# Second PSUM buffer for the pair sums in the last quad of the neighbour-max phase

A Trainium2 kernel in raw Bass, reviewed for correctness before it was run.

## The reference

~~~python
import numpy as np
import jax
import jax.numpy as jnp
def _softmax(x, axis=-1):
    return jax.nn.softmax(x, axis=axis)
def _gelu(x):
    return jax.nn.gelu(x, approximate=True)
def _silu(x):
    return jax.nn.silu(x)
def _sigmoid(x):
    return jax.nn.sigmoid(x)
def _layernorm(x, axis=-1, eps=1e-5):
    m = jnp.mean(x, axis=axis, keepdims=True)
    v = jnp.var(x, axis=axis, keepdims=True)
    return (x - m) / jnp.sqrt(v + eps)
def _scatter_add(tgt, idx, src, axis=0):
    return tgt.at[idx].add(src)
def _segment_sum(src, seg, n):
    return jax.ops.segment_sum(src, seg, n)
kernel_name = 'mk_adj_resnorm_d4_adj_128_d11013'
def setup_inputs(seed: int = 0):
    np.random.seed(seed)
    _w = jnp.asarray
    def _rec_inputs():
        import jax
        import jax.numpy as jnp
        _gk = jax.random.key(seed)
        x = -0.000929 + 1 * jax.random.normal(jax.random.fold_in(_gk, 1), (8192, 128), jnp.float32)
        _a = jax.random.bernoulli(jax.random.fold_in(_gk, 2), 0.00195312, (8192, 8192))
        _a = jnp.logical_or(_a, jnp.swapaxes(_a, -1, -2))
        _a = jnp.logical_or(_a, jnp.eye(8192, dtype=bool))
        adj = _a.astype(jnp.int32)
        return x, adj
    x, adj = _rec_inputs()
    def _L0_gnn_setup():
        import jax
        import jax.numpy as jnp
        import numpy as np
        from jax import lax
        N = 8192
        F = 128
        CHUNK = 64
        key = jax.random.key(seed)
        kx, ka = jax.random.split(key)
        X = jax.random.normal(kx, (N, F), dtype=jnp.float32)
        adj = jax.random.randint(ka, (N, N), 0, 2, dtype=jnp.int32)
        return {'X': X, 'adj': adj}
    _L0_gnn_all = _L0_gnn_setup()
    _L0_gnn_in = {k: v for k, v in _L0_gnn_all.items() if k in ()}
    del _L0_gnn_all
    def _L1_gnn_setup():
        import jax, jax.numpy as jnp
        import numpy as np
        N = 8192
        IN = 128
        OUT = 128
        THR = 0.0001
        ALPHA = 0.2
        NEG = -1000000000.0
        key = jax.random.key(seed)
        k1, k2, k3, k4 = jax.random.split(key, 4)
        inp = jax.random.normal(k1, (N, IN), jnp.float32)
        W = jax.random.normal(k2, (IN, OUT), jnp.float32) * (1.414 * np.sqrt(2.0 / (IN + OUT)))
        a = jax.random.normal(k3, (2 * OUT, 1), jnp.float32) * (1.414 * np.sqrt(2.0 / (2 * OUT + 1)))
        adj = jax.random.randint(k4, (N, N), 0, 2, jnp.int32)
        return {'input': inp, 'W': W, 'a': a, 'adj': adj, 'M': N}
    _L1_gnn_all = _L1_gnn_setup()
    _L1_gnn_in = {k: v for k, v in _L1_gnn_all.items() if k in ('W', 'a', )}
    del _L1_gnn_all
    def _L2_gnn_setup():
        import jax, jax.numpy as jnp
        import numpy as np
        N = 8192
        IN_F = 128
        OUT_F = 128
        ALPHA = 0.2
        NEG_FILL = -9000000000000000.0
        key = jax.random.key(seed)
        k_adj, k_h, k_w, k_a = jax.random.split(key, 4)
        adj = jax.random.randint(k_adj, (N, N), 0, 2, dtype=jnp.int32)
        h = jax.random.normal(k_h, (N, IN_F), dtype=jnp.float32)
        W = jax.random.normal(k_w, (IN_F, OUT_F), dtype=jnp.float32) * (2.0 / (IN_F + OUT_F)) ** 0.5
        a = jax.random.normal(k_a, (2 * OUT_F, 1), dtype=jnp.float32) * (2.0 / (2 * OUT_F + 1)) ** 0.5
        return {'adj': adj, 'h': h, 'W': W, 'a': a}
    _L2_gnn_all = _L2_gnn_setup()
    _L2_gnn_in = {k: v for k, v in _L2_gnn_all.items() if k in ('W', 'a', )}
    del _L2_gnn_all
    def _L3_gnn_setup():
        import jax, jax.numpy as jnp
        import numpy as np
        NEG_INF = -1000000000.0
        key = jax.random.key(seed)
        k1, k2, k3, k4 = jax.random.split(key, 4)
        N, Fin, Fout = (8192, 128, 128)
        h = jax.random.normal(k1, (N, Fin), dtype=jnp.float32)
        adj = jax.random.randint(k2, (N, N), 0, 2, dtype=jnp.int32)
        W = jax.random.normal(k3, (Fin, Fout), dtype=jnp.float32) * (1.0 / np.sqrt(Fin))
        a = jax.random.normal(k4, (2 * Fout,), dtype=jnp.float32) * (1.0 / np.sqrt(2 * Fout))
        return {'h': h, 'adj': adj, 'W': W, 'a': a}
    _L3_gnn_all = _L3_gnn_setup()
    _L3_gnn_in = {k: v for k, v in _L3_gnn_all.items() if k in ('W', 'a', )}
    del _L3_gnn_all
    return {
        "x": x,
        "adj": adj,
        "L1_gnn_W": _L1_gnn_in["W"],
        "L1_gnn_a": _L1_gnn_in["a"],
        "L2_gnn_W": _L2_gnn_in["W"],
        "L2_gnn_a": _L2_gnn_in["a"],
        "L3_gnn_W": _L3_gnn_in["W"],
        "L3_gnn_a": _L3_gnn_in["a"],
    }
def reference(x, adj, L1_gnn_W, L1_gnn_a, L2_gnn_W, L2_gnn_a, L3_gnn_W, L3_gnn_a):
    import jax
    import jax.numpy as jnp
    def _L0_gnn_ref(X, adj):
        import jax
        import jax.numpy as jnp
        import numpy as np
        from jax import lax
        N = 8192
        F = 128
        CHUNK = 64
        neg = jnp.finfo(X.dtype).min
        mask = adj != 0
        n, f = X.shape
        def body(_, mrows):
            vals = jnp.max(jnp.where(mrows[:, :, None], X[None, :, :], neg), axis=1)
            has_nbr = jnp.any(mrows, axis=1)
            return (None, jnp.where(has_nbr[:, None], vals, jnp.zeros((), X.dtype)))
        _, out = lax.scan(body, None, mask.reshape(n // CHUNK, CHUNK, n))
        return out.reshape(n, f)
    def _L1_gnn_ref(input, W, a, adj, M):
        import jax, jax.numpy as jnp
        import numpy as np
        N = 8192
        IN = 128
        OUT = 128
        THR = 0.0001
        ALPHA = 0.2
        NEG = -1000000000.0
        h = input @ W
        a_src = a[:OUT, 0]
        a_dst = a[OUT:, 0]
        e = jax.nn.leaky_relu((h[:M] @ a_src)[:, None] + (h @ a_dst)[None, :], negative_slope=ALPHA)
        valid = (adj[:M] > 0) & (h.sum(axis=1) != 0)[None, :]
        att = jax.nn.softmax(jnp.where(valid, e, NEG), axis=1)
        att = jnp.where(valid, att, 0.0)
        L = valid.sum(axis=1).astype(h.dtype)
        top = att.max(axis=1)
        attention = jnp.where(att >= THR, att, 0.0) * L[:, None]
        attention = jnp.where((top > THR)[:, None], attention, 0.0)
        h_prime = attention @ h
        return jax.nn.elu(h[:M] + h_prime)
    def _L2_gnn_ref(adj, h, W, a):
        import jax, jax.numpy as jnp
        import numpy as np
        N = 8192
        IN_F = 128
        OUT_F = 128
        ALPHA = 0.2
        NEG_FILL = -9000000000000000.0
        Wh = h @ W
        Wh1 = Wh @ a[:OUT_F, :]
        Wh2 = Wh @ a[OUT_F:, :]
        e = jax.nn.leaky_relu(Wh1 + Wh2.T, ALPHA)
        attention = jnp.where(adj > 0, e, jnp.float32(NEG_FILL))
        attention = jax.nn.softmax(attention, axis=1)
        h_prime = attention @ Wh
        return jax.nn.elu(h_prime)
    def _L3_gnn_ref(h, adj, W, a):
        import jax, jax.numpy as jnp
        import numpy as np
        NEG_INF = -1000000000.0
        Fout = W.shape[1]
        Wh = h @ W
        a1, a2 = (a[:Fout], a[Fout:])
        s_key = Wh @ a1
        s_qry = Wh @ a2
        e = jax.nn.leaky_relu(s_qry[:, None] + s_key[None, :], negative_slope=0.2)
        scores = jnp.where(adj > 0, e, jnp.float32(NEG_INF))
        attention = jax.nn.softmax(scores, axis=1)
        h_prime = attention @ Wh
        return jax.nn.elu(h_prime)
    x = _layernorm(x + _L0_gnn_ref(x, adj), axis=-1)
    x = _layernorm(x + _L1_gnn_ref(x, L1_gnn_W, L1_gnn_a, adj, 8192), axis=-1)
    x = _layernorm(x + _L2_gnn_ref(adj, x, L2_gnn_W, L2_gnn_a), axis=-1)
    x = _layernorm(x + _L3_gnn_ref(x, adj, L3_gnn_W, L3_gnn_a), axis=-1)
    return x
_drawn_inputs = setup_inputs
def setup_inputs(seed=0):
    import zlib
    import numpy as np
    out = dict(_drawn_inputs(seed))
    spreads = {}
    factors = {}
    for name, (base, spread) in spreads.items():
        noise = np.random.default_rng([zlib.crc32(name.encode()), seed]).standard_normal(out[name].shape)
        drawn = base * np.exp(spread * noise) if base else spread * noise
        out[name] = jnp.asarray(drawn.astype(out[name].dtype))
    for name, factor in factors.items():
        out[name] = (out[name] * factor).astype(out[name].dtype)
    return out
~~~

## The kernel before

This version passed the check below.

Parts that the change does not touch are left out, as marked.

~~~python
from contextlib import ExitStack
import concourse.bass as bass
from concourse import mybir
F32 = mybir.dt.float32
BF16 = mybir.dt.bfloat16
FP8 = mybir.dt.float8e4
I32 = mybir.dt.int32
U32 = mybir.dt.uint32
U8 = mybir.dt.uint8
U16 = mybir.dt.uint16
ALU = mybir.AluOpType
ACT = mybir.ActivationFunctionType
AXX = mybir.AxisListType.X
P = 128
N = 8192
F = 128
T = N // P
WORD = 16
WPG = P // WORD
COLS = 2 * WPG
NW = N // WORD
EXPONENT = 0x7F800000
MORE = 8
DEEP = 4
SLOTS = 24
SIZES = (12, 3, 2, 2, 5)
GROUPS = len(SIZES)
FIRST = [sum(SIZES[:g]) for g in range(GROUPS)]
SURE = 2
HALF = SLOTS // 2
LATER = 2
SRT = (SLOTS + 7) // 8 * 8
CI = 512
NC = N // CI
TC = CI // P
STORE_AT = (0, 1, 3, 5)
STORES = TC * len(STORE_AT)
TRB = 8
PIECES = 4
PW = N // PIECES
HT = PW // P // TRB
COUNT_AT = {2: (0, 1), 3: (2,), 4: (3,), 5: (4,), 6: (5,), 7: (6, 7)}
BIG = 3.0e38
EPS = 1e-5
THR = 1e-4
TINY = 1e-30
QJ = T // 4
SPREAD_AT = 51
THETA_AT = 56
RATIO_AT = 8
CHAIN = 2
LN_EXP = "natural_log_exp_and_others"
STEPS_SET = "sigmoid_and_others"
WR = 8
AR = 4
AHEAD_AT = 1
LAG = 4
STEEP = 2.0 ** 30
EXPO_AT = 50
XW_AT = 36
NORM = 8
BEHIND = 4
GXP = 8
# ... lines 64 to 67 left out
SPARE = []
SEMS = []
class Phase:
# ... lines 71 to 75 left out
    def take(self, name):
        self.all.append(self.nc.alloc_semaphore(name=name))
# ... lines 78 to 111 left out
def neighbour_max(nc, x, adj, mask_t, x_ext, nm, deg, consts):
    ident_b, ident, powers, code_no, firsts, found, due = consts
    with ExitStack() as ctx:
        sb = lambda n, s, d: ctx.enter_context(nc.sbuf_tensor(n, s, d))
        sem = SEMS[0]
        adjb = sb("adjb", [P, PIECES, PW], I32)
        stage = sb("stage", [P, 2, T, CI], FP8)
        lone = sb("lone", [P, 2, 2, CI], FP8)
        top = sb("top", [P, 2, CI], F32)
        merged = sb("merged", [P, CI], F32)
        ring = sb("ring", [P, SLOTS, F], F32)
        xs = sb("xs", [P, 3, T, F], BF16)
        codes = sb("codes", [P, NW], F32)
        keys = sb("keys", [P, NW + (DEEP - 1) * MORE], F32)
        many = sb("many", [P, MORE], F32)
        many_no = sb("many_no", [P, MORE], I32)
        many_high = sb("many_high", [P, DEEP - 1, MORE], F32)
        srt = sb("srt", [P, SRT], F32)
        bit = sb("bit", [P, SRT], I32)
        base = sb("base", [P, SRT], I32)
        pad = sb("pad", [P, SRT], F32)
        junk = sb("junk", [P, T], F32)
        idx = sb("idx", [P, 2, SRT], U32)
        need = sb("need", [P, 2, 4], BF16)
        need_i = sb("need_i", [1, 2, 4], I32)
        missed = sb("missed", [P, 1], F32)
        missed_all = sb("missed_all", [P, 1], F32)
        flag = sb("flag", [P, 1], I32)
        ones = sb("ones", [P, 1], BF16)
        tp = [ctx.enter_context(nc.psum_tensor(f"tp{i}", [P, TRB, P], BF16)) for i in range(2)]
        tally = ctx.enter_context(nc.psum_tensor("tally", [P, T, COLS], F32))
        first_ps = ctx.enter_context(nc.psum_tensor("first_ps", [P, 2, CI], F32))
        sums = ctx.enter_context(nc.psum_tensor("sums", [P, 2, CI], F32))
        cnt, code_ps, before = tally[:, :, COLS - 1], tally[:, :, 0:WPG], tally[:, :, WPG:COLS - 1]
        turned_ps = tp[1][:, :, :].rearrange("p a b -> p (a b)").bitcast(F32)
        need_ps = tp[1][0:1, 0, 0:8].bitcast(F32)
        high = keys[:, 0:NW]
        low_half = adjb[:, :, :].bitcast(BF16).rearrange("p h (n two) -> p h n two", two=2)[:, :, :, 0]
        x_in = sem("x_in")
        x_copied = sem("x_copied")
        split = sem("split")
        low_ready = sem("low_ready")
        low_in = sem("low_in")
        adj_in = [sem(f"adj_in{h}") for h in range(PIECES)]
        transposed = sem("transposed")
        evacuated = sem("evacuated")
        stage_out = [sem("stage_out0"), sem("stage_out1")]
        counted = sem("counted")
        cnt_used = sem("cnt_used")
        first_made = sem("first_made")
        lone_made = sem("lone_made")
        need_made = sem("need_made")
        need_summed = sem("need_summed")
        need_in = sem("need_in")
        sums_ready = sem("sums_ready")
        sums_used = sem("sums_used")
        top_turned = sem("top_turned")
        top_merged = sem("top_merged")
        top_used = sem("top_used")
        dve_step = sem("dve_step")
        side_step = sem("side_step")
        ring_step = sem("ring_step")
        idx_ready = sem("idx_ready")
        upper_free = sem("upper_free")
        lower_free = sem("lower_free")
# ... lines 177 to 188 left out
        block = ctx.enter_context(nc.Block())
        lim = xs[:, :, :, :].rearrange("p k t f -> p (k t f)").bitcast(F32)[:, 0:N]
        FJ = 32
        xb = stage[:, 0, :, :].rearrange("p a b -> p (a b)").bitcast(F32)[:, 0:FJ * F]
# ... lines 193 to 215 left out
        def _(pool):
            pool.dma_start(x_ext[0:N, :], x).then_inc(x_copied, 16)
            pool.wait_ge(low_ready, 1)
            pool.dma_start(x_ext[N:N + 1, :], top[0:1, 0, 0:F]).then_inc(low_in, 16)
            pool.wait_ge(x_copied, 16)
            pool.wait_ge(low_in, 16)
# ... lines 222 to 260 left out
            with pool.Fori(0, T // 2 - 1) as it:
                tile(it * 2, 0)
                tile(it * 2 + 1, 1)
            tile(T - 2, 0, False)
            tile(T - 1, 1, False)
            report()
            pool.wait_ge(missed_ready, 1)
            nc.gpsimd.partition_all_reduce(missed_all[:, :], missed[:, :], P, bass.bass_isa.ReduceOp.max).then_inc(missed_shared, 1)
        @block.scalar
        def _(act):
            act.sem_inc(evacuated, 2)
            def lone_pair(p, b):
                hold(act, first_made, p + 1)
                nc.scalar.activation(lone[:, b, :, :], first_ps[:, :, :], ACT.Relu, saturate=False).then_inc(lone_made, 1)
            def phase(t, q, k, turn=True, needs=True, pairs=None, quad=None):
                for e in range(8):
                    if turn:
                        if k == 0 and e == 0:
                            if quad > 0:
                                act.wait_ge(stage_out[q], quad * STORES * 16)
                        hold(act, transposed, t * 8 + e + 1)
                        nc.scalar.activation(stage[:, q, e * TRB:(e + 1) * TRB, k * P:(k + 1) * P],
                                             tp[e % 2][:, :, :].bitcast(U16), ACT.Sign, saturate=False).then_inc(evacuated, 1)
                    if e == 0 and needs:
                        hold(act, need_summed, t - 1)
                        nc.scalar.activation(need_i[0:1, k % 2, :], need_ps, ACT.Copy).then_inc(need_in, 1)
                    if pairs is not None and e + 1 in pairs[1]:
                        lone_pair(pairs[0] + e + 1, (e + 1) % 2)
                    if e in STORE_AT and t >= TC:
                        store(t // TC - 1, k * len(STORE_AT) + STORE_AT.index(e))
            def store(quad, piece):
                if piece == 0:
                    act.wait_ge(evacuated, 2 + (quad + 1) * TC * 8)
                g = T // STORES
                rows = mask_t[quad, :, piece * g * CI:(piece + 1) * g * CI]
                act.dma_start(rows, stage[:, quad % 2, piece * g:(piece + 1) * g, :].rearrange("p a b -> p (a b)").bitcast(U8)).then_inc(stage_out[quad % 2], 16)
            for k in range(TC):
                phase(k, 0, k, needs=k >= 2, pairs=(-8, {8}) if k == TC - 1 else None, quad=0)
            for k in range(TC):
                phase(TC + k, 1, k, pairs=(8 * k, set(range(1, 9))), quad=0)
            for it in range(1, NC // 2):
                for q in range(2):
                    for k in range(TC):
                        phase((it * 2 + q) * TC + k, q, k, pairs=((it * 2 + q - 1) * 32 + 8 * k, set(range(1, 9))), quad=it)
            for k in range(TC):
                phase(T + k, 0, k, turn=False, needs=k < 2, pairs=((NC - 1) * 32 + 8 * k, set(range(1, 9 if k < TC - 1 else 8))))
            for q in range(2):
                act.wait_ge(stage_out[q], NC // 2 * STORES * 16)
        @block.tensor
        def _(pe):
            pe.wait_ge(split, 5)
            def turn(t, e):
                if e % HT == 0:
                    hold(pe, adj_in[e // HT], (t + 1) * 16)
                pe.wait_ge(evacuated, t * 8 + e + 1)
                for i in range(TRB):
                    j = (e * TRB + i) * P
                    last = nc.tensor.transpose(tp[e % 2][:, i, :], low_half[:, j // PW, j % PW:j % PW + P], ident_b[:, :])
                last.then_inc(transposed, 1)
            def rows_in_need(s, k, turns):
                hold(pe, evacuated, (s + 2) * 8 + 2 if turns else T * 8 + 2)
                hold(pe, need_made, s + 1)
                nc.tensor.matmul(need_ps, ones[:, :], need[:, k % 2, :], start=True, stop=True).then_inc(need_summed, 1)
            def count(q, k, e):
                for g in range(e * TRB, (e + 1) * TRB):
                    last = nc.tensor.matmul(tally[:, g, :], stage[:, q, g, k * P:(k + 1) * P], powers[:, :], start=True, stop=True)
                return last
            def firsts_of(p, q, n):
                hold(pe, lone_made, p)
                for a in range(2):
                    last = nc.tensor.matmul(first_ps[:, a, :], firsts[:, :], stage[:, q, 2 * n + a, :], start=True, stop=True)
                last.then_inc(first_made, 1)
            def sum_pair(p, b, n):
                hold(pe, lone_made, p + 1)
                hold(pe, sums_used, p + 1)
                for a in range(2):
                    for part_ in range(3):
                        last = nc.tensor.matmul(sums[:, a, :], xs[:, part_, 2 * n + a, :], lone[:, b, a, :], start=(part_ == 0), stop=(part_ == 2))
                last.then_inc(sums_ready, 1)
            def turn_top(quad):
                hold(pe, top_merged, quad + 1)
                for k in range(TC):
                    last = nc.tensor.transpose(turned_ps[:, k * P:(k + 1) * P], merged[:, k * P:(k + 1) * P], ident[:, :])
                last.then_inc(top_turned, 1)
            def phase(t, q, k, turns=True, needs=True, quad=None, tops=True):
                for e in range(8):
                    if turns:
                        if e == 1 and needs:
                            hold(pe, need_in, t - 1)
                        if e == 1 and k == 0 and quad is not None and tops:
                            hold(pe, top_used, quad)
                        turn(t, e)
                    if e == 0 and needs:
                        rows_in_need(t - 2, k, turns)
                    n = 8 * k + e
                    if quad is not None:
                        p = quad * 32 + n
                        if k == 0 and e == 0 and tops:
                            firsts_of(p + 1, 1 - q, n + 1)
                            sum_pair(p, n % 2, n)
                            hold(pe, evacuated, t * 8 + 2 if turns else T * 8 + 2)
                            if needs:
                                hold(pe, need_in, t - 1)
                            turn_top(quad - 1)
                        else:
                            if n + 1 < 32:
                                firsts_of(p + 1, 1 - q, n + 1)
                            elif turns:
                                firsts_of(p + 1, q, 0)
                            sum_pair(p, n % 2, n)
                    elif k == TC - 1 and e == 7:
                        hold(pe, evacuated, t * 8 + 8 + 2)
                        for a in range(2):
                            last = nc.tensor.matmul(first_ps[:, a, :], firsts[:, :], stage[:, q, a, :], start=True, stop=True)
                        last.then_inc(first_made, 1)
                    if turns and e >= 2:
                        if e == 2:
                            hold(pe, cnt_used, t + 1)
                        hold(pe, evacuated, t * 8 + COUNT_AT[e][-1] + 1 + 2)
                        for block_ in COUNT_AT[e]:
                            last = count(q, k, block_)
                        if e == 7:
                            last.then_inc(counted, 1)
            for k in range(TC):
                phase(k, 0, k, needs=k >= 2)
            for k in range(TC):
                phase(TC + k, 1, k, quad=0, tops=False)
            for it in range(1, NC // 2):
                for q in range(2):
                    for k in range(TC):
                        phase((it * 2 + q) * TC + k, q, k, quad=it * 2 + q - 1)
            for k in range(TC):
                phase(T + k, 0, k, turns=False, needs=k < 2, quad=NC - 1)
            turn_top(NC - 1)
        @block.vector
        def _(dve):
            dve.sem_inc(sums_used, 1)
            dve.sem_inc(cnt_used, 1)
            steps = Steps(dve, dve_step)
            side = Steps(dve, side_step)
            tree = Steps(dve, ring_step)
            nc.vector.memset(top[0:1, 0, 0:F], -BIG).then_inc(low_ready, 1)
            steps.do(nc.vector.memset(ones[:, :], 1.0))
            steps.do(nc.vector.memset(need[:, :, :], 0.0))
            dve.wait_ge(x_in, 16)
            for k in range(3):
                nc.vector.tensor_copy(xs[:, k, :, :], nm[:, :, :]).then_inc(split, 1)
                dve.wait_ge(split, 2 * k + 1)
                if k < 2:
                    nc.vector.tensor_tensor(out=nm[:, :, :], in0=nm[:, :, :], in1=xs[:, k, :, :], op=ALU.subtract).then_inc(split, 1)
                    dve.wait_ge(split, 2 * k + 2)
            dve.wait_ge(low_in, 16)
            def pair(p, n):
                hold(dve, sums_ready, p + 1)
                if n == 0:
                    nc.vector.tensor_copy(top[:, :, :], sums[:, :, :]).then_inc(sums_used, 1)
                else:
                    nc.vector.tensor_tensor(out=top[:, :, :], in0=top[:, :, :], in1=sums[:, :, :], op=ALU.max).then_inc(sums_used, 1)
            def larger(to, first, second, number):
                tree.settle()
                return nc.vector.tensor_tensor(out=ring[:, to:to + number, :], in0=ring[:, first:first + number, :],
                                               in1=ring[:, second:second + number, :], op=ALU.max)
            def into(s, first, second):
                tree.settle()
                one = lambda i: nm[:, bass.ds(s, 1), :] if i is None else ring[:, i:i + 1, :]
                return nc.vector.tensor_tensor(out=nm[:, bass.ds(s, 1), :], in0=one(first), in1=one(second), op=ALU.max)
            def merge(quad):
                hold(dve, sums_used, (quad + 1) * (T // 2) + 1)
                nc.vector.tensor_tensor(out=merged[:, :], in0=top[:, 0, :], in1=top[:, 1, :], op=ALU.max).then_inc(top_merged, 1)
            def take_top(quad):
                hold(dve, top_turned, quad + 1)
                tiles = nm[:, bass.ds(quad * TC, TC), :].rearrange("p k f -> p (k f)")
                nc.vector.tensor_tensor(out=tiles, in0=tiles, in1=turned_ps, op=ALU.max).then_inc(top_used, 1)
            def phase(t, k, extracts=True, finishes=True, quad=None, tops=True):
                s = t - 1
                old = t - 3
                h = HALF
                tops = tops and quad is not None and k == 0
                def bits(ap):
                    return ap.bitcast(I32)
                def step(e):
                    if quad is not None:
                        pair(quad * 32 + 8 * k + e, 8 * k + e)
                x, y = codes[:, :], many[:, :]
                by_group = lambda ap: ap.rearrange("p (g w) -> p g w", w=WPG)
                if tops:
                    merge(quad - 1)
                if finishes:
                    hold(dve, gathered, (old + 1) * 16 * SIZES[0])
                    larger(0, 0, h // 2, h // 2).then_inc(upper_free, 1)
                if extracts:
                    hold(dve, counted, s + 1)
                    steps.did(nc.vector.tensor_scalar(bits(by_group(high)), bits(code_ps), EXPONENT, None, ALU.bitwise_and))
                    side.did(nc.vector.tensor_scalar(junk[:, :], cnt, -1.0, 0.0, ALU.add, ALU.max))
                    side.did(nc.vector.tensor_reduce(deg[:, bass.ds(s, 1)], cnt, axis=AXX, op=ALU.add))
                if tops:
                    hold(dve, top_merged, quad)
                step(0)
                if tops:
                    take_top(quad - 1)
                if finishes:
                    hold(dve, upper_free, old + 2)
                    tree.did(larger(0, 0, h // 4, h // 4))
                if extracts:
                    steps.settle()
                    steps.did(nc.vector.scalar_tensor_tensor(out=by_group(high)[:, :, 1:WPG], in0=before, scalar=0.0, in1=by_group(high)[:, :, 1:WPG],
                                                             op0=ALU.is_equal, op1=ALU.mult))
                if finishes:
                    tree.did(larger(0, 0, 1, 1))
                if extracts:
                    side.settle()
                    side.did(nc.vector.tensor_reduce(due[:, bass.ds(s, 1)], junk[:, :], axis=AXX, op=ALU.add))
                step(1)
                if extracts:
                    steps.settle()
                    side.settle()
                    nc.vector.tensor_tensor(out=by_group(x), in0=code_ps, in1=by_group(high), op=ALU.subtract).then_inc(cnt_used, 1)
                if finishes:
                    into(old, 0, 2).then_inc(lower_free, 1)
                if extracts:
                    hold(dve, cnt_used, s + 2)
                    steps.do(nc.vector.tensor_scalar(bits(high), bits(x), EXPONENT, None, ALU.bitwise_and))
                    steps.did(nc.vector.tensor_tensor(out=x, in0=x, in1=high, op=ALU.subtract))
                step(2)
                if extracts:
# ... lines 486 to 488 left out
                    steps.settle()
                    steps.did(nc.vector.max(out=y, in_=x))
                step(3)
                if extracts:
# ... lines 493 to 502 left out
                for d in range(DEEP - 1):
# ... lines 504 to 506 left out
                    if d == 0:
                        step(4)
                    if finishes and d == 1:
                        tree.did(larger(h, h, h + 1, 1))
                    if finishes and d == 2:
                        tree.did(larger(h, h, h + 2, 1))
                    if extracts:
# ... lines 514 to 521 left out
                if extracts:
                    side.settle()
                    steps.settle()
                    steps.did(nc.vector.max(out=srt[:, 0:8], in_=keys[:, :]))
                step(5)
                for r in range(1, SRT // 8):
                    if extracts:
                        steps.settle()
                        steps.did(nc.vector.match_replace(out=keys[:, :], in_to_replace=srt[:, 8 * r - 8:8 * r], in_values=keys[:, :], imm_value=0.0))
                        steps.settle()
                        steps.did(nc.vector.max(out=srt[:, 8 * r:8 * r + 8], in_=keys[:, :]))
                    step(5 + r)
                if extracts:
# ... lines 535 to 548 left out
            for k in range(TC):
                phase(TC + k, k, quad=0, tops=False)
            for quad in range(2, NC):
                for k in range(TC):
# ... lines 553 to 564 left out
            steps.do(nc.vector.tensor_scalar(lowest[:, :], lowest[:, :], 1.0, None, ALU.min))
            steps.do(nc.vector.tensor_tensor(out=due[:, :], in0=due[:, :], in1=lowest[:, :], op=ALU.max))
            nc.vector.tensor_reduce(missed[:, :], due[:, :], axis=AXX, op=ALU.max).then_inc(missed_ready, 1)
            dve.wait_ge(missed_shared, 1)
            nc.vector.tensor_copy(flag[:, :], missed_all[:, :]).then_inc(flag_ready, 1)
# ... lines 570 to 573 left out
            with dve.If(more != 0):
# ... lines 575 to 577 left out
                with dve.Fori(0, T) as t:
# ... lines 579 to 584 left out
                    with dve.Fori(0, chunks) as s:
# ... lines 586 to 590 left out
                        hold(dve, fb_step, n + 1)
                        nc.vector.tensor_reduce(ring[:, 1, :], tmp.rearrange("p (j f) -> p f j", f=F), axis=AXX, op=ALU.max).then_inc(fb_step, 1)
                        hold(dve, fb_step, n + 2)
                        nc.vector.tensor_tensor(out=ring[:, 0, :], in0=ring[:, 0, :], in1=ring[:, 1, :], op=ALU.max).then_inc(fb_step, 1)
                        hold(dve, fb_step, n + 3)
                    nc.vector.tensor_copy(nm[:, bass.ds(t, 1), :].rearrange("p o f -> p (o f)"), ring[:, 0, :]).then_inc(fb_adj_used, 1)
                    hold(dve, fb_adj_used, t + 2)
def first_norm(nc, x, X, deg, has, stats):
    with ExitStack() as ctx:
        sem = SEMS[0]
        bn = ctx.enter_context(nc.sbuf_tensor("bn0", [P, T, 6], F32))
        xin = ctx.enter_context(nc.sbuf_tensor("xin", [P, T, F], F32))
# ... lines 603 to 620 left out
def attention_layer(nc, layer, W, a_src, a_dst, mask_t, X, has, stats, rstd, ident, lastrow, nhd, dest, out=None):
    cut, fresh = layer == 1, layer <= 2
    with ExitStack() as ctx:
        sb = lambda n, s, d: ctx.enter_context(nc.sbuf_tensor(f"{n}_{layer}", s, d))
# ... lines 625 to 628 left out
        XT = sb("XT", [P, N], F32)
        GX = sb("GX", [P, T, F], F32)
        Wn = sb("Wn", [P, F], F32)
        WT = sb("WT", [P, F], F32)
        Wa = None if cut else sb("Wa", [P, F + 1], F32)
        A3 = sb("A3", [P, 3], F32)
        U3 = sb("U3", [P, 3], F32)
# ... lines 636 to 638 left out
        D = sb("D", [P, 2], F32)
        nb = sb("nb", [P, 3], F32)
        E = sb("E", [P, T], F32)
        G = sb("G", [P, T], F32)
        zc = sb("zc", [P, 1], F32)
        mrow = sb("mrow", [1, F + 1], F32)
        cm = None if cut else sb("cm", [P, P], F32)
        if cut:
            steep = sb("steep", [P, 1], F32)
# ... lines 648 to 659 left out
        banks = [ctx.enter_context(nc.psum_tensor(f"bank{i}_{layer}", [P, 512], F32)) for i in range(8)]
        m = sb("m", [P, 2, T, CI], FP8)
        mask_in = [[sem(f"mask_in{b}{k}") for k in range(4)] for b in range(2)]
        def load_mask(sp, c, b, k):
            src = mask_t[bass.ds(c, 1), :, :].rearrange("c p (t n) -> p (c t) n", n=CI)
            sp.dma_start(m[:, b, k * QJ:(k + 1) * QJ, :].bitcast(U8), src[:, k * QJ:(k + 1) * QJ, :]).then_inc(mask_in[b][k], 16)
        with ExitStack() as pctx:
            psem = lambda n: SEMS[0](f"{n}_{layer}")
            if cut:
                B = pctx.enter_context(nc.sbuf_tensor("B_1", [P, T], F32))
                low = pctx.enter_context(nc.sbuf_tensor("low_1", [P, 1], F32))
                rest = pctx.enter_context(nc.sbuf_tensor("rest_1", [P, T], F32))
# ... lines 672 to 678 left out
            NG = T // 4
# ... lines 680 to 688 left out
            def _(pool):
                pool.wait_ge(dm_sb, 1)
                nc.gpsimd.partition_all_reduce(D[:, 0:1 + cut], dm[:, 0:1 + cut], P, bass.bass_isa.ReduceOp.max).then_inc(d_all, 1)
            @block.tensor
            def _(pe):
# ... lines 694 to 707 left out
                for g in range(NG):
                    if fresh and g % (NORM // 4) == 0:
                        pe.wait_ge(x_ready, g // (NORM // 4) + 1)
                    if g >= 4:
# ... lines 712 to 726 left out
            def _(act):
# ... lines 728 to 733 left out
                for g in range(NG):
                    act.wait_ge(tr, g + 1)
                    nc.scalar.activation(XT[:, g * CI:(g + 1) * CI], banks[g % 4][:, :], ACT.Copy).then_inc(ev, 1)
                act.wait_ge(nb_sb, 1)
                nc.scalar.activation(E[:, :], sdh[:, :, 1], ACT.Exp, bias=nb[:, 0:1], scale=0.8).then_inc(egb, 1)
# ... lines 739 to 743 left out
            def _(dve):
# ... lines 745 to 750 left out
                if fresh:
                    dve.wait_ge(rstd_made, 2)
                    for g in range(T // NORM):
                        at = slice(g * NORM, (g + 1) * NORM)
                        wide = lambda ap: ap.unsqueeze(2).to_broadcast([P, NORM, F])
                        s.do(nc.vector.tensor_tensor(out=X[:, at, :], in0=X[:, at, :], in1=wide(stats[:, at, 0]), op=ALU.subtract))
                        nc.vector.tensor_tensor(out=X[:, at, :], in0=X[:, at, :], in1=wide(rstd[:, at]), op=ALU.mult).then_inc(x_ready, 1)
# ... lines 758 to 774 left out
                if cut:
                    s.did(nc.vector.tensor_reduce(dm[:, 1:2], sdh[:, :, 0:2], axis=mybir.AxisListType.XY, op=ALU.max))
                    s.do(nc.vector.tensor_reduce(low[:, :], sdh[:, :, 0:2], axis=mybir.AxisListType.XY, op=ALU.min))
                    s.do(nc.vector.tensor_scalar(low[:, :], low[:, :], -1.0, None, ALU.mult))
                    s.do(nc.vector.tensor_tensor(out=dm[:, 1:2], in0=dm[:, 1:2], in1=low[:, :], op=ALU.max))
                nc.vector.tensor_reduce(dm[:, 0:1], sdh[:, :, 1], axis=AXX, op=ALU.max).then_inc(dm_sb, 1)
                dve.wait_ge(d_all, 1)
                for k, r in enumerate((-0.8, -0.2, -1.0)):
                    s.did(nc.vector.tensor_scalar(nb[:, k:k + 1], D[:, 0:1], r, None, ALU.mult))
                if cut:
                    s.did(nc.vector.tensor_scalar(zcol[:, :], sdh[:, :, 0], D[:, 0:1], 0.0, ALU.add, ALU.max))
                s.settle()
                dve.sem_inc(nb_sb, 1)
                dve.wait_ge(egb, 4 if cut else 2)
                if cut:
                    s.do(nc.vector.tensor_scalar(steep[:, :], D[:, 1:2], 2.5 / STEEP, TINY, ALU.mult, ALU.add))
# ... lines 791 to 811 left out
                if cut:
# ... lines 813 to 824 left out
                    s.do(nc.vector.tensor_copy(dest["km"][:, :, 6], v))
                else:
                    dve.wait_ge(mean_ps, 1)
                    s.did(nc.vector.tensor_copy(mrow[0:1, 0:F], banks[4][0:1, 0:F]))
                    s.did(nc.vector.memset(mrow[0:1, F:F + 1], 1.0))
                s.settle()
        w = sb("w", [P, WR, CI], F32)
        qb = sb("q", [P, 2, CI], F32)
        num = sb("num", [P, CI], F32)
        hp = sb("hp", [P, TC, F], F32)
        ex = num[:, :].rearrange("p (k f) -> p k f", f=F) if cut else sb("ex", [P, TC, F], F32)[:, :, :]
        rd = sb("rd", [P, TC], F32)
        z = None if cut else sb("z", [P, 2, CI], F32)
        nhc = None if cut else sb("nhc", [1, 2, CI], F32)
        z_ps, z_made, nh_in = sem("z_ps"), sem("z_made"), [sem("nh_in0"), sem("nh_in1")]
# ... lines 840 to 875 left out
        PO = CI // 2
        made = [0]
        def chunks(eng, chunk, end, say_last=False):
            chunk(0, 0, True)
            with eng.Fori(0, NC // 2 - 1) as it:
# ... lines 881 to 904 left out
        if cut:
            @block.gpsimd
            def _(pool):
# ... lines 908 to 914 left out
                def chunk(c, b):
# ... lines 916 to 924 left out
                    hold(pool, post_used, c + 1)
                    nc.gpsimd.tensor_copy(xt[:, :], XT[:, bass.ds(c * CI, CI)]).then_inc(xt_made, 1)
                with pool.Fori(0, NC // 2) as it:
                    chunk(it * 2, 0)
                    chunk(it * 2 + 1, 1)
        else:
            @block.gpsimd
            def _(pool):
                def load(c, b):
                    pool.dma_start(nhc[0:1, b, :], nhd[:, bass.ds(c * CI, CI)]).then_inc(nh_in[b], 16)
                for b in range(2):
                    load(b, b)
# ... lines 937 to 941 left out
        def _(pe):
            def row_terms(c):
                if cut and (not isinstance(c, int) or c > 0):
                    hold(pe, th_done, c)
                nc.tensor.matmul(row_bank[:, :], Urep[:, :], XT[:, bass.ds(c * CI, CI)], start=True, stop=True).then_inc(z_ps, 1)
            def turn_parts(c):
                if not isinstance(c, int) or c > 0:
# ... lines 949 to 971 left out
            def lifted_scores(c, b, j):
# ... lines 973 to 978 left out
                nc.tensor.matmul(out[:, :], three[:, :], parts[:, :], start=True, stop=False)
                nc.tensor.matmul(out[:, :], lift[:, :], m[:, b, j, :], start=False, stop=True).then_inc(lifted, 1)
            def denominators(c, b, j):
                for d in range(2):
# ... lines 983 to 1005 left out
            def turn_limits(c):
# ... lines 1007 to 1010 left out
                last.then_inc(theta_turned, 1)
            def chunk(c, b, first, last_chunk=False):
                if first:
                    row_terms(0)
# ... lines 1015 to 1023 left out
                for j in range(T):
# ... lines 1025 to 1038 left out
                    if first and j % GXP == 0:
                        pe.wait_ge(gx_made, (j // GXP + 1) * (1 if cut else 2))
                    w_in_order.wait()
                    last = nc.tensor.matmul(acc[b][:, :], GX[:, j, :], w[:, j % WR, :], start=(j == 0), stop=(j == T - 1))
# ... lines 1043 to 1049 left out
        def _(act):
# ... lines 1051 to 1083 left out
            def limits(c, b, expo_of=None):
                nc.scalar.preload_act_table_set(STEPS_SET)
                for j in range(T):
# ... lines 1087 to 1091 left out
                    hold(act, lifted, c * T + j + 1)
                    nc.scalar.activation(above[:, j % AR, :], lift_ps[j % 2][:, :], ACT.Sigmoid, bias=offset[:, j:j + 1], saturate=False).then_inc(g_made, 1)
                hold(act, g_used, AR + (c + 1) * T)
                nc.scalar.activation(den7[:, :], banks[4][:, :], ACT.Copy).then_inc(den_sb, 1)
# ... lines 1096 to 1145 left out
        def _(dve):
# ... lines 1147 to 1213 left out
            def weigh(i):
# ... lines 1215 to 1217 left out
                if not cut:
                    nc.vector.tensor_copy(GX[:, at, F - 1], G[:, at]).then_inc(gx_made, 1)
            def chunk(c, b, first, last_chunk=False):
                q = qb[:, b, :]
                if first:
# ... lines 1223 to 1225 left out
                if cut:
                    hold(dve, th_done, c + 1)
                    def keep(j):
                        if j % QJ == 0:
                            hold(dve, mask_in[b][j // QJ], wait_of(c, b))
                        nc.vector.scalar_tensor_tensor(out=u[:, j % 4, :], in0=theta[:, b, :], scalar=E[:, j:j + 1], in1=m[:, b, j, :],
                                                       op0=ALU.is_le, op1=ALU.mult, saturate=False).then_inc(u_made, 1)
                    keep(0)
                    for j in range(T):
# ... lines 1235 to 1240 left out
                        nc.vector.scalar_tensor_tensor(out=w[:, j % WR, :], in0=q, scalar=E[:, j:j + 1], in1=u[:, j % 4, :],
                                                       op0=ALU.max, op1=ALU.mult).then_inc(w_made, 1)
                        if j == 36 and not first:
                            post(c - 1, 1 - b)
                        if j == 48 and not first:
                            post_rest(c - 1, 1 - b)
                else:
                    for j in range(T):
# ... lines 1249 to 1253 left out
                        nc.vector.scalar_tensor_tensor(out=w[:, j % WR, :], in0=q, scalar=E[:, j:j + 1], in1=m[:, b, j, :],
                                                       op0=ALU.max, op1=ALU.mult).then_inc(w_made, 1)
                        if j == 24 and not first:
                            post(c - 1, 1 - b)
# ... lines 1258 to 1271 left out
def program(nc, x, adj, W1, a1, W2, a2, W3, a3, out):
    mask_t = nc.dram_tensor("mask_t", [NC, P, T * CI], U8, kind="Internal").ap()
    x_ext = nc.dram_tensor("x_ext", [N + 1, F], F32, kind="Internal").ap()
    nhd = nc.dram_tensor("nhd", [1, N], F32, kind="Internal").ap()
    with ExitStack() as ctx:
        SPARE[:] = [ctx.enter_context(nc.semaphore("spare"))]
        sb = lambda n, s, d: ctx.enter_context(nc.sbuf_tensor(n, s, d))
        X = sb("X", [P, T, F], F32)
# ... lines 1280 to 1286 left out
        with Phase(nc), ExitStack() as c0:
            sb0 = lambda n, s, d: c0.enter_context(nc.sbuf_tensor(n, s, d))
# ... lines 1289 to 1292 left out
            with ExitStack() as c1:
                power_i = c1.enter_context(nc.sbuf_tensor("power_i", [P, WPG], I32))
                earlier = c1.enter_context(nc.sbuf_tensor("earlier", [P, WPG - 1], F32))
                firsts_f = c1.enter_context(nc.sbuf_tensor("firsts_f", [P, WPG, WORD], F32))
# ... lines 1297 to 1341 left out
        with Phase(nc), ExitStack() as c2:
            nohas = c2.enter_context(nc.sbuf_tensor("nohas", [P, T], F32))
            nhT = c2.enter_context(nc.sbuf_tensor("nhT", [T, P], F32))
            tps = c2.enter_context(nc.psum_tensor("tps", [T, P], F32))
# ... lines 1346 to 1371 left out
_INS = ["x", "adj", "L1_gnn_W", "L1_gnn_a", "L2_gnn_W", "L2_gnn_a", "L3_gnn_W", "L3_gnn_a"]
def kernel(**inputs):
# ... lines 1374 to 1378 left out
    for name in _INS:
# ... lines 1380 to 1383 left out
        args.append(nc.dram_tensor(f"in_{name}", a.shape, mybir.dt.from_np(a.dtype), kind="ExternalInput").ap())
    out = nc.dram_tensor("out", (N, F), F32, kind="ExternalOutput").ap()
# ... lines 1386 to 1389 left out
~~~

## The change

In the last quad there are no more tiles to transpose or count, so the two `tally` banks are free once the last tile has been extracted. The change uses them as a second buffer for the pair sums: odd pairs after the eighth go to `spare_sums`, even ones stay in `sums`. TensorE can then build the next pair's sums while VectorE still folds the previous pair into `top`, because its wait on `sums_used` is relaxed by one.

~~~diff
--- before.py
+++ after.py
@@ -142,8 +142,10 @@
         tally = ctx.enter_context(nc.psum_tensor("tally", [P, T, COLS], F32))
         first_ps = ctx.enter_context(nc.psum_tensor("first_ps", [P, 2, CI], F32))
         sums = ctx.enter_context(nc.psum_tensor("sums", [P, 2, CI], F32))
         cnt, code_ps, before = tally[:, :, COLS - 1], tally[:, :, 0:WPG], tally[:, :, WPG:COLS - 1]
+        spare_sums = tally[:, :, :].rearrange("p t c -> p (t c)")[:, 0:2 * CI].rearrange("p (a n) -> p a n", a=2)
+        sums_of = lambda n, lasts: spare_sums if lasts and n > TC * 2 and n % 2 else sums[:, :, :]
         turned_ps = tp[1][:, :, :].rearrange("p a b -> p (a b)").bitcast(F32)
         need_ps = tp[1][0:1, 0, 0:8].bitcast(F32)
         high = keys[:, 0:NW]
         low_half = adjb[:, :, :].bitcast(BF16).rearrange("p h (n two) -> p h n two", two=2)[:, :, :, 0]
@@ -329,14 +331,17 @@
                 hold(pe, lone_made, p)
                 for a in range(2):
                     last = nc.tensor.matmul(first_ps[:, a, :], firsts[:, :], stage[:, q, 2 * n + a, :], start=True, stop=True)
                 last.then_inc(first_made, 1)
-            def sum_pair(p, b, n):
+            def sum_pair(p, b, n, lasts=False):
                 hold(pe, lone_made, p + 1)
-                hold(pe, sums_used, p + 1)
+                if lasts and n == TC * 2 + 1:
+                    pe.wait_ge(cnt_used, T + 1)
+                hold(pe, sums_used, p if lasts and n > TC * 2 else p + 1)
+                out = sums_of(n, lasts)
                 for a in range(2):
                     for part_ in range(3):
-                        last = nc.tensor.matmul(sums[:, a, :], xs[:, part_, 2 * n + a, :], lone[:, b, a, :], start=(part_ == 0), stop=(part_ == 2))
+                        last = nc.tensor.matmul(out[:, a, :], xs[:, part_, 2 * n + a, :], lone[:, b, a, :], start=(part_ == 0), stop=(part_ == 2))
                 last.then_inc(sums_ready, 1)
             def turn_top(quad):
                 hold(pe, top_merged, quad + 1)
                 for k in range(TC):
@@ -366,9 +371,9 @@
                             if n + 1 < 32:
                                 firsts_of(p + 1, 1 - q, n + 1)
                             elif turns:
                                 firsts_of(p + 1, q, 0)
-                            sum_pair(p, n % 2, n)
+                            sum_pair(p, n % 2, n, not turns)
                     elif k == TC - 1 and e == 7:
                         hold(pe, evacuated, t * 8 + 8 + 2)
                         for a in range(2):
                             last = nc.tensor.matmul(first_ps[:, a, :], firsts[:, :], stage[:, q, a, :], start=True, stop=True)
@@ -409,14 +414,15 @@
                 if k < 2:
                     nc.vector.tensor_tensor(out=nm[:, :, :], in0=nm[:, :, :], in1=xs[:, k, :, :], op=ALU.subtract).then_inc(split, 1)
                     dve.wait_ge(split, 2 * k + 2)
             dve.wait_ge(low_in, 16)
-            def pair(p, n):
+            def pair(p, n, lasts):
+                sums = sums_of(n, lasts)
                 hold(dve, sums_ready, p + 1)
                 if n == 0:
-                    nc.vector.tensor_copy(top[:, :, :], sums[:, :, :]).then_inc(sums_used, 1)
+                    nc.vector.tensor_copy(top[:, :, :], sums).then_inc(sums_used, 1)
                 else:
-                    nc.vector.tensor_tensor(out=top[:, :, :], in0=top[:, :, :], in1=sums[:, :, :], op=ALU.max).then_inc(sums_used, 1)
+                    nc.vector.tensor_tensor(out=top[:, :, :], in0=top[:, :, :], in1=sums, op=ALU.max).then_inc(sums_used, 1)
             def larger(to, first, second, number):
                 tree.settle()
                 return nc.vector.tensor_tensor(out=ring[:, to:to + number, :], in0=ring[:, first:first + number, :],
                                                in1=ring[:, second:second + number, :], op=ALU.max)
@@ -439,9 +445,9 @@
                 def bits(ap):
                     return ap.bitcast(I32)
                 def step(e):
                     if quad is not None:
-                        pair(quad * 32 + 8 * k + e, 8 * k + e)
+                        pair(quad * 32 + 8 * k + e, 8 * k + e, quad == NC - 1)
                 x, y = codes[:, :], many[:, :]
                 by_group = lambda ap: ap.rearrange("p (g w) -> p g w", w=WPG)
                 if tops:
                     merge(quad - 1)
~~~

## The check

The check is the build for the chip, then a run in the instruction-level simulator with its race detector on. The run must end, and the outputs must be finite and agree with the reference within bounds. The ways it can end:

A. it passes
B. a data race: two accesses to the same memory (SBUF, PSUM or DRAM) that nothing orders, a PSUM bank conflict among them
C. a semaphore race: a wait that different increments can meet, or an increment or clear that is not ordered with a wait and can change what the wait sees
D. deadlock or hang: instructions wait on each other for ever, whether the build finds the cycle, the simulator stops, or the run times out
E. NaN or inf turns up in an output or on the way
F. wrong values: finite, but they differ from the reference by more than the check allows
G. a read of memory that was never written or still holds another tile's data, or an access out of bounds
H. the build refuses the kernel: no space, an operand or instruction that the hardware rules do not allow, or a check of the builder such as low-precision accumulation
I. the chip stops the program with an error

## The review, before the run

**Geometry.** `tally` is 64 × 16 fp32, which is 4 KiB or two banks. `tp` takes two banks, `first_ps` two and `sums` two, so all eight are filled and `tally` is bank-aligned. `spare_sums[:, a, :]` is exactly one bank. Each `a` starts with `start=True`, so the three parts accumulate correctly. Safe.

**Choice of buffer.** TensorE passes `not turns` and VectorE passes `quad == NC - 1`. Both mean the phases `T + k`, over Python integers. The n = 0 call takes the default, which is also `sums`. Safe.

**Old use of `tally`.** The last readers are the extraction of tile 63 in phase T. The `code_ps` subtract settles `steps` and `side`, then brings `cnt_used` to 1 + 64 = 65. TensorE waits for `T + 1` = 65 at n = 9, before the first write of the spare banks. VectorE makes that increment after pair 1, so there is no cycle. Safe.

**Reuse of the sum buffers.** `sums_used` starts at 1 and gains 1 per pair, so a value of p means pairs 0 to p−2 have been read. Pair n = 9 writes fresh banks. Pair 10 writes `sums` after pair 8 was read, and pair 11 writes the spare banks after pair 9 was read. Safe.

**`lone` and `first_ps`.** `firsts_of(p)` stands behind `sum_pair(p-2)` in TensorE's order, and its `first_made` gates `lone_pair(p)`. This never depended on `sums_used`. Safe.

**`top`: the place of least trust.** Every pair after the first executes `tensor_tensor(out=top, in0=top, in1=sums, op=ALU.max)`. Pair p therefore reads and overwrites what pair p−1 wrote, on the same engine. `pair` has only one wait, `hold(dve, sums_ready, p + 1)`.

Before the change that wait was enough through TensorE. `sum_pair(p)` waited for `sums_used >= p + 1`, so pair p−1 had completed before `sums_ready` could reach p+1. The single PSUM buffer was also ordering the accumulator in SBUF.

The relaxed wait breaks that chain. Take n = 25, p = 15·32 + 25 = 505. TensorE waits for `sums_used >= 505`, which is 1 + 504, so only pairs 0 to 503 are known complete. It then raises `sums_ready` to 506, and VectorE may start pair 505. Nothing says that pair 504 has finished writing `top`. The route through `lone_made` and `first_made` leads only to earlier TensorE work, whose `sums_used` waits are older still.

In phases k = 1 and 2 the `ring` tree's `settle()` calls may happen to cover some gaps. In phase k = 3, `old` is 64, past the last tile, and there is nothing to extract. Pairs 24 to 31 then appear to run back to back with no other wait.

Program order on VectorE does not close this. The Trainium skill's page on VectorE's perf modes says the drain between operations does not make a same-engine read-after-write safe without a semaphore. The kernel follows that rule elsewhere: `merge` holds on VectorE's own `sums_used`, `top_merged` is held before the next `step(0)`, and `larger` settles first.

By time alone the accesses may well not overlap. TensorE needs eight 512-column matmuls per pair, while VectorE needs about 1024 cycles. Values could thus come out right, but a detector that asks for ordering will still report the read and write of `top`. A `hold(dve, sums_used, p + 1)` in `pair` for these trips would restore the order and keep the PSUM overlap.

**Semaphores and numerics.** `sums_used` and `cnt_used` are raised only by VectorE, and the arithmetic and its order are unchanged. `merge(NC - 1)` still waits for all 512 pairs.

Chances: A 12%, B 82%, C 1%, D 1%, E 0.5%, F 1.5%, G 1%, H 1%, I 0%.

Forecast: B

## The result

The version failed with a data race.

~~~text
RaceCondition: Single-core race (core 0)
READ(top) without proper synchronization with prior op WRITE(top) which is DVE instruction #3271, but this READ is only synchronized with DVE instructions through #3270.
Prior Instruction I-25376 : DVE TensorTensor wait:S[sums_ready]>=490 out=[dt.float32@top_set:[[1024, 128], [1, 1024]]] in=[dt.float32@top_set:[[1024, 128], [1, 1024]], dt.float32@tally_set:[[1024, 128], [1, 1024]]] op=AluOpType.max  update:S[sums_used]++1
Current Instruction I-25380 : DVE TensorTensor wait:S[sums_ready]>=491 out=[dt.float32@top_set:[[1024, 128], [1, 1024]]] in=[dt.float32@top_set:[[1024, 128], [1, 1024]], dt.float32@sums_set:[[1024, 128], [1, 1024]]] op=AluOpType.max  update:S[sums_used]++1
~~~

## The repair

A later version passed the same check. Against the failing version:

~~~diff
--- before.py
+++ after.py
@@ -411,18 +411,20 @@
             for k in range(3):
                 nc.vector.tensor_copy(xs[:, k, :, :], nm[:, :, :]).then_inc(split, 1)
                 dve.wait_ge(split, 2 * k + 1)
                 if k < 2:
                     nc.vector.tensor_tensor(out=nm[:, :, :], in0=nm[:, :, :], in1=xs[:, k, :, :], op=ALU.subtract).then_inc(split, 1)
                     dve.wait_ge(split, 2 * k + 2)
             dve.wait_ge(low_in, 16)
             def pair(p, n, lasts):
                 sums = sums_of(n, lasts)
+                if lasts and n > TC * 2:
+                    hold(dve, sums_used, p + 1)
                 hold(dve, sums_ready, p + 1)
                 if n == 0:
                     nc.vector.tensor_copy(top[:, :, :], sums).then_inc(sums_used, 1)
                 else:
                     nc.vector.tensor_tensor(out=top[:, :, :], in0=top[:, :, :], in1=sums, op=ALU.max).then_inc(sums_used, 1)
             def larger(to, first, second, number):
                 tree.settle()
                 return nc.vector.tensor_tensor(out=ring[:, to:to + number, :], in0=ring[:, first:first + number, :],
                                                in1=ring[:, second:second + number, :], op=ALU.max)
~~~

## Why

The fault is a lost ordering between consecutive updates of `top`. It comes from one changed line on TensorE:

`hold(pe, sums_used, p if lasts and n > TC * 2 else p + 1)`

On VectorE, `pair` has a single wait, `hold(dve, sums_ready, p + 1)`. For every n but 0 it then runs `nc.vector.tensor_tensor(out=top[:, :, :], in0=top[:, :, :], in1=sums, op=ALU.max)`, so each such pair reads what the previous pair wrote.

`sums_used` starts at 1 and gains 1 per pair. Before the change `sum_pair(p)` needed p + 1, which means pairs 0 to p−1 were complete. `sums_ready` reaching p + 1 therefore told VectorE that its own previous update had landed. With p in place of p + 1, only pairs 0 to p−2 are known complete.

The message gives the trip. The last quad starts at p = 15 × 32 = 480. `wait:S[sums_ready]>=490` is p + 1 = 490, so the prior instruction is p = 489, n = 9. That is the first odd pair after the eighth, and its input is indeed `tally_set`. The current one, `>=491`, is p = 490, n = 10, reading `sums_set`. TensorE's wait for pair 490 is `sums_used >= 490`, which covers pairs up to 488. Pair 489's write of `top` is not covered.

Pair 489 against pair 488 has the same weak wait, yet it was not the pair reported. Between `step(0)` and `step(1)` stand two tree operations, and `larger(0, 0, 1, 1)` settles on the one issued after pair 488.

Between `step(1)` and `step(2)` the only operation appears to be `into(old, 0, 2)`. Its `settle()` waits for `larger(0, 0, 1, 1)`, issued just before pair 489. That fits "only synchronized with DVE instructions through #3270" against a write by #3271. This reading rests on the class `Steps` and on the calls of the last phases, whose lines are left out.

The repair adds two lines in `pair`:

`if lasts and n > TC * 2:`
`hold(dve, sums_used, p + 1)`

The condition covers exactly the pairs whose TensorE wait was relaxed. The value p + 1 is met only when pairs 0 to p−1 have all completed, since each raises `sums_used` on its own instruction. VectorE waits on work it has already issued, so the wait adds no cycle. Pair n = 8 needs nothing, because TensorE still waits for p + 1 there.

This is a cure and not a silencing: the missing edge now exists as a real semaphore wait. TensorE's relaxed wait is untouched, so it may still fill one sum buffer while VectorE reads the other. The repaired version passed.

The lines that define `spare_sums` and `sums_of`, and the wait `pe.wait_ge(cnt_used, T + 1)`, have nothing to do with the fault. The repair leaves them as they were.

The evidence does not show what values the failing version would have produced, nor which later pairs the detector would have flagged.

## On a chip

Harm on a chip is possible but not shown. The Trainium skill's VectorE page reports stale reads on trn2 between consecutive VectorE operations with no semaphore, but its measured cases are a per-partition scalar and the tail of a tile just written, and it reports that one intervening VectorE operation removed the staleness. In the reported trip `into` stands between the two updates, and both walk the same 1024 columns in the same order. Pairs 24 to 31 appear to have no operation between them. Whether any of these updates would ever return a stale value was not run.

## The review in hindsight

The review was right in letter and cause. The deciding step was to ask what the old wait had protected besides the PSUM buffer: "The single PSUM buffer was also ordering the accumulator in SBUF." It then counted `sums_used >= 505` as pairs 0 to 503 and found pair 504 uncovered. It also refused to take program order on VectorE as enough, and it proposed the wait that the repair adds.

Its worked trip, n = 25, was not the one reported. It said of phases k = 1 and 2 only that the `settle()` calls "may happen to cover some gaps" and did not go through them. Following the tree operations through phase k = 1 would, on the same reading of `Steps`, have shown that pair 9 is covered by `larger(0, 0, 1, 1)`. It would also have shown that `into` before pair 10 settles only on work issued before pair 9. That places the first report at n = 10, as it came.

## What to carry to other kernels

When a change adds a second buffer and relaxes a producer's wait by one, list everything the old wait ordered, not only the buffer itself. A consumer that accumulates in place may have been getting its own previous completion through the producer's semaphore. After relaxing it, give the accumulator its own wait on that completion. Program order on VectorE does not replace it: the race detector rejected it here, and the skill's VectorE page warns against relying on it.
